# A change to a kernel

A Trainium2 kernel in raw Bass. Each change is traced through the code before it is run; then its result is given, and at the end why.

## The inputs

From the reference program:

~~~python
kernel_name = 'mk_sandwich_d2_jaxref_r4_7f4602'
~~~

The reference program's inputs, by name, type and shape:

~~~text
L0_attn_x: float32 [8, 512, 256]
L0_attn_ln1_w: float32 [256]
L0_attn_ln1_b: float32 [256]
L0_attn_Wqk: float32 [64, 256]
L0_attn_bqk: float32 [64]
L0_attn_Wv: float32 [512, 256]
L0_attn_bv: float32 [512]
L0_attn_Wg: float32 [512, 256]
L0_attn_bg: float32 [512]
L0_attn_Wo: float32 [256, 512]
L0_attn_bo: float32 [256]
L0_attn_ln2_w: float32 [256]
L0_attn_ln2_b: float32 [256]
L0_attn_gamma: float32 [4, 64]
L0_attn_beta: float32 [4, 64]
L0_attn_pos_emb: float32 [65]
L0_ffn_W_r: float32 [256, 256]
L0_ffn_W_k: float32 [256, 256]
L0_ffn_W_v: float32 [256, 256]
L0_ffn_mu_r: float32 [256]
L0_ffn_mu_k: float32 [256]
L1_attn_w_qkv: float32 [768, 256]
L1_attn_wq_map: float32 [16, 16]
L1_attn_bq_map: float32 [16]
L1_attn_wk_map: float32 [16, 16]
L1_attn_bk_map: float32 [16]
L1_attn_w_out: float32 [256, 256]
L1_ffn_wg: float32 [256, 8]
L1_ffn_w1: float32 [8, 256, 512]
L1_ffn_w3: float32 [8, 256, 512]
L1_ffn_w2: float32 [8, 512, 256]
~~~

## The kernel

This version passes the check below. Parts that the changes do not touch are left out, as marked.

~~~python
import numpy as np
from contextlib import ExitStack
import concourse.bass as bass
from concourse import mybir
F32 = mybir.dt.float32
F32R = mybir.dt.float32r
BF16 = mybir.dt.bfloat16
I32 = mybir.dt.int32
ALU = mybir.AluOpType
ACT = mybir.ActivationFunctionType
AX = mybir.AxisListType
B, T, D = 8, 512, 256
P = 128
TT = T // P
# ... lines 15 to 24 left out
NE, CAP, HID = 8, 1024, 512
class Steps:
# ... lines 27 to 31 left out
    def did(self, ins):
        ins.then_inc(self.sem, 1)
        self.count += 1
# ... lines 35 to 39 left out
    def loop(self, lo, hi, body, per):
        first = self.count
        with self.eng.Fori(lo, hi) as i:
            self.reg, self.per, self.lo = i, per, lo
            body(i)
        assert self.count - first == per, (self.count - first, per)
        self.reg, self.count = None, first + per * (hi - lo)
def tile_of(x, b, t):
    return x[:, bass.ds(b * (TT * D) + t * D, D)]
def batch_of(x, b):
    return x[:, bass.ds(b * (TT * D), TT * D)]
class Norm:
# ... lines 52 to 64 left out
    def stats(self, nc, steps, tiles, var_ready, twice=False, minus=False):
        for t in range(len(tiles)):
            steps.did(nc.vector.bn_stats(self.st[:, t, :], tiles[t]))
        steps.settle()
        steps.did(nc.vector.tensor_tensor(self.dif[:, :], self.st[:, :, 1], self.st[:, :, 4], ALU.subtract))
        steps.did(nc.vector.tensor_tensor(self.sum[:, :], self.st[:, :, 1], self.st[:, :, 4], ALU.add))
        steps.did(nc.vector.tensor_tensor(self.cv[:, :], self.st[:, :, 2], self.st[:, :, 5], ALU.add))
        steps.settle()
        steps.did(nc.vector.tensor_tensor(self.sq[:, :], self.dif[:, :], self.dif[:, :], ALU.mult))
        steps.did(nc.vector.tensor_scalar(self.mean[:, :], self.sum[:, :], -0.5 if minus else 0.5, None, ALU.mult))
        steps.settle()
        steps.did(nc.vector.scalar_tensor_tensor(out=self.v[:, :], in0=self.sq[:, :], scalar=D / 4.0,
                                                 in1=self.cv[:, :], op0=ALU.mult, op1=ALU.add))
        steps.settle()
        a, e = (1 + EPS, EPS * EPS) if twice else (1.0, EPS)
        nc.vector.tensor_scalar(self.var[:, :], self.v[:, :], a / D, e, ALU.mult, ALU.add).then_inc(var_ready, 1)
    STATS_STEPS = TT + 6
    def root(self, pool, rstd_ready):
        pool.tensor_tensor(self.rstd[:, :], self.var[:, :], self.mhalf[:, :], ALU.pow).then_inc(rstd_ready, 1)
    def root_shift(self, pool, rstd_ready, at, shift_ready):
        self.root(pool, rstd_ready)
        pool.wait_ge(rstd_ready, at)
# ... lines 87 to 89 left out
    def apply(self, nc, out, in_, t):
        return nc.vector.tensor_scalar(out, in_, self.mean[:, t:t + 1], self.rstd[:, t:t + 1],
                                       ALU.subtract, ALU.mult)
def gau_layer(nc, s, w):
    x, nm, bank, ident = s.x, s.norm, s.bank, s.ident
    with ExitStack() as ctx:
# ... lines 96 to 129 left out
        zn = sb("zn", [P, TT, D])
# ... lines 131 to 137 left out
        var_ready, rstd_ready = sem("var_ready"), sem("rstd_ready")
# ... lines 139 to 148 left out
        def _(sp):
            sp.dma_start(batch_of(x, 0), w["x"][0]).then_inc(x_first, 16)
# ... lines 151 to 162 left out
            for b in range(1, B):
                sp.dma_start(batch_of(x, b), w["x"][b]).then_inc(x_rest, 16)
            sp.wait_ge(dve_step, Norm.STATS_STEPS + 3)
            sp.dma_start(rel_dram, rel_row[0, :]).then_inc(rel_out, 16)
            sp.wait_ge(rel_out, 16)
            for g in range(2):
                sp.dma_start(rel_flip[g * GROUP:(g + 1) * GROUP, :],
                             bass.AP(tensor=rel_dram.tensor, offset=0, ap=[[1, GROUP], [1, GROUP]])).then_inc(rel_in, 16)
        W_EARLY, W_LATE, W_ROWS = 16 * 7, 16 * 5, 16 * 6
        @block.gpsimd
        def _(pool):
            pool.memset(nm.mhalf[:, :], -0.5).then_inc(fill, 1)
            pool.memset(s.norm2.mhalf[:, :], -0.5).then_inc(fill, 1)
# ... lines 176 to 178 left out
            pool.wait_ge(var_ready, 1)
            nm.root(pool, rstd_ready)
            def rest(b, at):
                pool.wait_ge(var_ready, at)
                nm.root(pool, rstd_ready)
                pool.wait_ge(zn_ready, TT * b + TT)
                pool.tensor_tensor(wz[:, :, :], zn[:, :, :], ln2[:, 0:1, :].to_broadcast([P, TT, D]), ALU.mult)\
                    .then_inc(wz_ready, 1)
                pool.wait_ge(var_ready, at + 1)
                nm.root(pool, rstd_ready)
            def body(b, first=False, last=False):
                for j in (1, 0):
                    pool.wait_ge(lin_ready, 2 * b + 2 - j)
                    pool.tensor_tensor(lcos[:, j, :], lin[:, j, :], cos[:, :], ALU.mult).then_inc(lcos_ready, 1)
                if not first:
                    rest(b - 1, 3 * b)
                if not last:
                    pool.wait_ge(var_ready, 3 * b + 2)
                    nm.root(pool, rstd_ready)
            body(0, first=True)
            with pool.Fori(1, B - 1) as b:
# ... lines 200 to 203 left out
        def _(act):
# ... lines 205 to 218 left out
            def body(b, last=False):
                act.wait_ge(qk_done, b + 1)
                nc.scalar.activation(sT[:, :], bank[2][:, :], ACT.Silu, bias=bqk[:, :]).then_inc(s_ready, 1)
                for t in range(TT):
                    act.wait_ge(v_biased, TT * b + t + 1)
                    nc.scalar.activation(v[:, t, :], v[:, t, :], ACT.Silu).then_inc(v_ready, 1)
                for e in range(EC):
                    if e == 3:
                        act.wait_ge(kv_done, b + 1)
                        nc.scalar.activation(kv[QK:P, :], bank[7][QK:P, :], ACT.Copy, scale=1.0 / T).then_inc(kv_ready, 1)
                    if e == 2:
                        act.wait_ge(kT_done, b + 1)
                        nc.scalar.activation(k_tok[:, :, :], bank[7][:, :].rearrange("p (t n) -> p t n", t=TT),
                                             ACT.Copy).then_inc(k_ready, 1)
                    act.wait_ge(g_done, EC * b + e + 1)
                    nc.scalar.activation(gT[:, e, :], bank[5 + e % 2][:, :], ACT.Silu, bias=bg[:, e:e + 1])\
                        .then_inc(g_ready, 1)
                if not last:
                    move_xn(b + 1)
            nc.scalar.preload_act_table(ACT.Silu)
            move_xn(0)
            with act.Fori(0, B - 1) as b:
# ... lines 241 to 243 left out
        def _(dve):
            steps = s.steps.on(dve)
            def front_stats(b):
                nm.stats(nc, steps, [tile_of(x, b, t) for t in range(TT)], var_ready, twice=True)
            def front_norm(b, at):
                dve.wait_ge(rstd_ready, at)
                for t in range(TT):
                    nm.apply(nc, z[:, t * D:(t + 1) * D], tile_of(x, b, t), t).then_inc(z_ready, 1)
            def rest_stats(b):
                dve.wait_ge(y_moved, TT // 2 * (b + 1))
                nm.stats(nc, steps, [y[:, t, :] for t in range(TT)], var_ready)
            def rest_norm(at):
                dve.wait_ge(rstd_ready, at)
                for t in range(TT):
                    nm.apply(nc, zn[:, t, :], y[:, t, :], t).then_inc(zn_ready, 1)
            def rest_affine(b):
                dve.wait_ge(wz_ready, b + 1)
                steps.did(nc.vector.tensor_tensor(y[:, :, :], wz[:, :, :], ln2[:, 1:2, :].to_broadcast([P, TT, D]), ALU.add))
                steps.settle()
                nm.stats(nc, steps, [y[:, t, :] for t in range(TT)], var_ready)
            def rest_add(b, at):
                dve.wait_ge(rstd_ready, at)
                for t in range(TT):
                    steps.did(nm.apply(nc, zn[:, t, :], y[:, t, :], t))
                steps.settle()
                steps.did(nc.vector.tensor_tensor(batch_of(x, b), batch_of(x, b),
                                                  zn[:, :, :].rearrange("p t c -> p (t c)"), ALU.add))
            REST = 2 * Norm.STATS_STEPS + TT + 2
            def body(b, first=False, last=False):
                dve.wait_ge(s_ready, b + 1)
                for j in (1, 0):
                    nc.vector.tensor_scalar(lin[:, j, :], sT[:, :], gamma[:, j:j + 1], beta[:, j:j + 1],
                                            ALU.mult, ALU.add).then_inc(lin_ready, 1)
                for t in range(TT):
                    dve.wait_ge(v_done, TT * b + t + 1)
                    nc.vector.tensor_tensor(v[:, t, :], bank[5 + t % 2][:, :], bv_row[:, :], ALU.add)\
# ... lines 280 to 287 left out
                for i, j in enumerate((1, 0)):
                    dve.wait_ge(lcos_ready, 2 * b + i + 1)
                    nc.vector.tensor_tensor(rope[:, j, :], lcos[:, j, :], lsin[:, j, :], ALU.add).then_inc(rope_ready, 1)
# ... lines 291 to 295 left out
                for g in range(2):
                    rows = slice(g * GROUP, (g + 1) * GROUP)
                    steps.did(nc.vector.scalar_tensor_tensor(
                        out=sim[rows, :, :], in0=bank[2][rows, :].rearrange("p (t i) -> p t i", t=TT)[:, :, rows],
                        scalar=1.0 / GROUP, in1=rel[rows, :, :].to_broadcast([GROUP, TT, GROUP]), op0=ALU.mult, op1=ALU.add))
# ... lines 301 to 315 left out
                for i in range(TT // 2):
                    dve.wait_ge(y_done, TT // 2 * b + i + 1)
                    nc.vector.tensor_tensor(y[:, 2 * i:2 * i + 2, :], bank[5 + i][:, :].rearrange("p (t c) -> p t c", t=2),
                                            bo_row[:, :].rearrange("p (a c) -> p a c", a=1).to_broadcast([P, 2, D]),
                                            ALU.add).then_inc(y_moved, 1)
            BODY = 4 + Norm.STATS_STEPS + REST
# ... lines 322 to 335 left out
            steps.loop(1, B - 1, body, BODY)
# ... lines 337 to 342 left out
        def _(pe):
# ... lines 344 to 419 left out
            with pe.Fori(0, B - 1) as b:
                body(b)
            body(B - 1, final=True)
def mix_layer(nc, s, w):
    x, nm, nm2, bank, ident = s.x, s.norm, s.norm2, s.bank, s.ident
    with ExitStack() as ctx:
# ... lines 426 to 437 left out
        zn = sb("zn", [P, TT, D])
        w_in, fill = sem("w_in"), sem("fill")
        var_ready, rstd_ready = sem("var_ready"), sem("rstd_ready")
# ... lines 441 to 455 left out
        def _(pool):
            pool.memset(zT[:, :, 0:1], 0.0).then_inc(fill, 1)
            pool.wait_ge(fill, 1)
            def root_z(b):
                pool.wait_ge(var_ready, b + 1)
                nm.root(pool, rstd_ready)
            def body(b, last=False):
                if not last:
                    root_z(b + 1)
                for m in range(KC):
                    pool.wait_ge(k_ready, KC * b + m + 1)
                    pool.tensor_tensor(kaT[:, m, :], kT[:, m, :], kT[:, m, :], ALU.mult).then_inc(ka_ready, 1)
                pool.wait_ge(yvar_ready, b + 1)
                nm2.root_shift(pool, yrstd_ready, b + 1, yshift_ready)
            root_z(0)
            with pool.Fori(0, B - 1) as b:
# ... lines 472 to 474 left out
        def _(act):
# ... lines 476 to 479 left out
            def body(b, first=False, last=False):
                if not first:
                    norm_y(b - 1)
                for m in range(KC):
                    act.wait_ge(k_done, KC * b + m + 1)
                    nc.scalar.activation(kT[:, m, :], bank[2 + m][:, :], ACT.Relu).then_inc(k_ready, 1)
                for i in range(TT // 2):
                    act.wait_ge(r_done, TT // 2 * b + i + 1)
                    if not first:
                        act.wait_ge(y_ready, TT // 2 * b)
                    nc.scalar.activation(r[:, 2 * i:2 * i + 2, :], bank[4 + i][:, :].rearrange("p (t c) -> p t c", t=2),
                                         ACT.Sigmoid).then_inc(r_ready, 1)
                if not last:
                    move_zT(b + 1)
            def norm_y(b):
                act.wait_ge(yshift_ready, b + 1)
                for t in range(TT):
                    nm2.scaled(nc, zn[:, t, :], y[:, t, :], t).then_inc(zn_ready, 1)
# ... lines 498 to 500 left out
            with act.Fori(1, B - 1) as b:
# ... lines 502 to 505 left out
        def _(dve):
            steps = s.steps.on(dve)
            def front_stats(b):
                nm.stats(nc, steps, [tile_of(x, b, t) for t in range(TT)], var_ready)
            def front_norm(b):
                dve.wait_ge(rstd_ready, b + 1)
                for t in range(TT):
                    nm.apply(nc, z[:, t * D:(t + 1) * D], tile_of(x, b, t), t).then_inc(z_ready, 1)
            def shift(b):
# ... lines 515 to 518 left out
                for i, (dst, ready) in enumerate(((xkT, xk_ready), (xrT, xr_ready))):
                    for k in range(KC):
                        nc.vector.scalar_tensor_tensor(out=dst[:, k, :], in0=dT[:, k, :], scalar=mu[:, 1 - i, k:k + 1],
                                                       in1=zT[:, k, 0:T], op0=ALU.mult, op1=ALU.add).then_inc(ready, 1)
            def gate(b):
# ... lines 524 to 529 left out
                nm2.stats(nc, steps, [y[:, t, :] for t in range(TT)], yvar_ready, minus=True)
            def rest(b):
                dve.wait_ge(zn_ready, TT * b + TT)
                nc.vector.tensor_tensor(batch_of(x, b), batch_of(x, b),
                                        zn[:, :, :].rearrange("p t c -> p (t c)"), ALU.add).then_inc(sum_ready, 1)
            def body(b, first=False, last=False):
                if not last:
                    front_stats(b + 1)
                    front_norm(b + 1)
                if not first:
                    rest(b - 1)
                if not last:
                    shift(b + 1)
                gate(b)
# ... lines 544 to 549 left out
            steps.loop(1, B - 1, body, KC + 2 * Norm.STATS_STEPS)
# ... lines 551 to 553 left out
        def _(pe):
# ... lines 555 to 561 left out
            def body(b, first=False, last=False):
                pe.wait_ge(xk_ready, KC * b + KC)
                for m in range(KC):
                    for k in range(KC):
                        mm = nc.tensor.matmul(bank[2 + m][:, :], wk[:, k, m * P:(m + 1) * P], xkT[:, k, :],
                                              start=k == 0, stop=k == KC - 1)
                    mm.then_inc(k_done, 1)
                pe.wait_ge(xr_ready, KC * b + KC)
                for t in range(TT):
                    for k in range(KC):
                        mm = nc.tensor.matmul(bank[4 + t // 2][:, (t % 2) * D:(t % 2 + 1) * D],
                                              xrT[:, k, t * P:(t + 1) * P], wr[:, k, :], start=k == 0, stop=k == KC - 1)
                    if t % 2:
                        mm.then_inc(r_done, 1)
                if not last:
                    trans_z(b + 1)
                pe.wait_ge(ka_ready, KC * b + KC)
                if not first:
                    pe.wait_ge(y_ready, TT // 2 * b)
                for t in range(TT):
                    for m in range(KC):
                        mm = nc.tensor.matmul(bank[6 + t // 2][:, (t % 2) * D:(t % 2 + 1) * D],
                                              kaT[:, m, t * P:(t + 1) * P], wv[:, m, :], start=m == 0, stop=m == KC - 1)
                    if t % 2:
                        mm.then_inc(kv_done, 1)
# ... lines 587 to 589 left out
            with pe.Fori(1, B - 1) as b:
                body(b)
            body(B - 1, last=True)
def hedgehog_layer(nc, s, w):
    x, nm, bank, ident = s.x, s.norm, s.bank, s.ident
    NF = 2 * HEADS * 2 * HD
    QW = NF // 2
    with ExitStack() as ctx:
# ... lines 598 to 621 left out
        zn = sb("zn", [P, TT, D])
# ... lines 623 to 625 left out
        var_ready, rstd_ready = sem("var_ready"), sem("rstd_ready")
# ... lines 627 to 650 left out
        def _(pool):
# ... lines 652 to 655 left out
            pool.wait_ge(var_ready, 1)
            nm.root(pool, rstd_ready)
# ... lines 658 to 664 left out
            def body(b, first=False, last=False):
                for t in range(TT):
                    g = TT * b + t
                    if not (last and t == TT - 1):
                        args(g + 1)
                    for i in range(HPC // 2):
                        pool.wait_ge(odd_moved, HPC // 2 * g + i + 1)
                        pool.tensor_tensor(att[:, 2 * i + 1, :, :], att[:, 2 * i + 1, :, :],
                                           causal[:, :, :].to_broadcast([P, FC, P]), ALU.mult).then_inc(odd_ready, 1)
                    if t == 0 and not last:
                        pool.wait_ge(var_ready, 2 * b + (2 if first else 1))
                        nm.root(pool, rstd_ready)
                    if t == 1 and not first:
                        pool.wait_ge(var_ready, 2 * b + (1 if last else 2))
                        nm.root(pool, rstd_ready)
            args(0)
            body(0, first=True)
            with pool.Fori(1, B - 1) as b:
                body(b)
            body(B - 1, last=True)
            pool.wait_ge(var_ready, 2 * B)
            nm.root(pool, rstd_ready)
        @block.scalar
        def _(act):
# ... lines 689 to 711 left out
            def body(b, first=False, last=False):
                for t in range(TT):
                    g = TT * b + t
                    nxt = not (last and t == TT - 1)
                    if not (first and t < 2):
                        move_o(g - 2, (t - 2) % TT, b)
                    for i, dst in enumerate((qT, kT)):
                        act.wait_ge(fT_done, 2 * g + i + 1)
                        copy(dst[:, :], bank[i][:, :], fT_ready)
                    if nxt:
                        move_v(g + 1, (t + 1) % 2)
                    for i in range(HPC // 2):
                        act.wait_ge(sc_done, HPC * g + 2 * i + 2)
                        copy(att[:, 2 * i + 1, :, :], bank[5][:, :].rearrange("p (c i) -> p c i", c=FC), odd_moved)
                        if i == 0 and nxt:
                            exps(g + 1)
                    if t == 2 and not last:
                        move_zT(b + 1)
                    move_yu(g)
                    if not (first and t == 0):
                        move_yT(g - 1)
# ... lines 733 to 740 left out
            with act.Fori(1, B - 1) as b:
# ... lines 742 to 747 left out
        def _(dve):
            steps = s.steps.on(dve)
            def front_stats(b):
                nm.stats(nc, steps, [tile_of(x, b, t) for t in range(TT)], var_ready)
            def front_norm(b, at):
                dve.wait_ge(rstd_ready, at)
                for t in range(TT):
                    nm.apply(nc, z[:, t * D:(t + 1) * D], tile_of(x, b, t), t).then_inc(z_ready, 1)
            def rest_stats(b):
                dve.wait_ge(o_ready, TT * b + TT)
                nm.stats(nc, steps, [o[:, t, :] for t in range(TT)], var_ready)
            def rest_norm(b, at):
                dve.wait_ge(rstd_ready, at)
                for t in range(TT):
                    nm.apply(nc, zn[:, t, :], o[:, t, :], t).then_inc(o_read, 1)
            def rest_add(b):
                dve.wait_ge(o_read, TT * b + TT)
                steps.did(nc.vector.tensor_tensor(batch_of(x, b), batch_of(x, b),
                                                  zn[:, :, :].rearrange("p t c -> p (t c)"), ALU.add))
            def project(g):
                dve.wait_ge(p_done, g + 1)
                nc.vector.tensor_tensor(p[:, :, :].rearrange("p (m h) e -> p m h e", m=2),
                                        bank[2][:, :].rearrange("p (m h e) -> p m h e", m=2, h=HEADS),
                                        bias[:, :, :, :].to_broadcast([P, 2, HEADS, HD]), ALU.add).then_inc(p_ready, 1)
# ... lines 772 to 774 left out
            def softmax(g, par):
                dve.wait_ge(exp_ready, g + 1)
                e = ex[:, :, :, :].rearrange("p h s e -> p (h s) e")
                steps.did(nc.vector.tensor_reduce(tot[:, :, 0], e, AX.X, ALU.add))
# ... lines 779 to 792 left out
            def body(b, first=False, last=False):
                for t in range(TT):
# ... lines 795 to 819 left out
                    for r in range(HPC):
                        rs, cs = slice(r * 2 * HD, (r + 1) * 2 * HD), slice(r * VW, (r + 1) * VW)
                        block_r = state[rs, :, r * 2 * HD:r * 2 * HD + VW]
                        if t < TT - 1:
                            nc.vector.tensor_tensor(block_r, block_r, b_st[rs, 0:HEADS * VW].rearrange(
                                "p (c n) -> p c n", c=FC)[:, :, cs], ALU.add).then_inc(st_ready, 1)
# ... lines 826 to 833 left out
            BODY = TT * 4 + 1 + 2 * Norm.STATS_STEPS
            dve.wait_ge(fill, 3)
            body(0, first=True)
            steps.loop(1, B - 1, body, BODY)
# ... lines 838 to 843 left out
        def _(pe):
# ... lines 845 to 956 left out
            with pe.Fori(1, B - 1) as b:
# ... lines 958 to 966 left out
BLK = CAP // P
BITS = 30
ROUNDS = BITS // 2
def route(nc, s, w):
    x, norms, bank, ident = s.x, (s.norm, s.norm2), s.bank, s.ident
    GE = G_TILES * NE
    with ExitStack() as ctx:
# ... lines 974 to 985 left out
        unit = sb("unit", [P, ROUNDS])
        next_cand = sb("next_cand", [P, ROUNDS * 3], I32)
# ... lines 988 to 990 left out
        inc, low, cand = sb("inc", [P, 1], I32), sb("low", [P, 1], I32), sb("cand", [P, 3], I32)
# ... lines 992 to 1009 left out
        pair = sb("pair", [P, NE, 2, BLK])
        w_in, c_in, fill = sem("w_in"), sem("c_in"), sem("fill")
        var_ready, rstd_ready, z_ready = sem("var_ready"), sem("rstd_ready"), sem("z_ready")
# ... lines 1013 to 1023 left out
        acc_rows = s.acc_dram.rearrange("(g p) c -> p g c", p=P)
        @block.sync
        def _(sp):
# ... lines 1027 to 1033 left out
            with sp.Fori(0, B // 2) as i:
                for par in range(2):
                    b = 2 * i + par
                    sp.wait_ge(z_ready, TT * b + TT)
                    sp.dma_start(z_rows[:, bass.ds(TT * b, TT), 0:D], z[:, par, :].rearrange("p (t c) -> p t c", t=TT))\
                        .then_inc(z_out[par], 16)
                    sp.dma_start(acc_rows[:, bass.ds(TT * b, TT), :], zeros[:, :].rearrange("p (t c) -> p t c", t=TT))\
# ... lines 1041 to 1048 left out
        def _(pool):
            pool.memset(zeros[:, :], 0.0).then_inc(fill, 1)
            with pool.Fori(0, B // 2) as i:
                for par in range(2):
                    pool.wait_ge(var_ready, 2 * i + par + 1)
                    norms[par].root(pool, rstd_ready)
# ... lines 1055 to 1063 left out
        def _(act):
            nc.scalar.preload_act_table(ACT.Exp)
            with act.Fori(0, B) as b:
# ... lines 1067 to 1077 left out
                nc.scalar.activation(hot_lo[:, e % 2, G_TILES - LATE:G_TILES, :], off[:, e % 2, :, :], ACT.Relu,
                                     bias=1.0, scale=-1.0).then_inc(hot_late, 1)
        @block.vector
        def _(dve):
            steps = s.steps.on(dve)
            def stats(b, par):
                norms[par].stats(nc, steps, [tile_of(x, b, t) for t in range(TT)], var_ready)
            def norm(i, par):
                b = 2 * i + par
                dve.wait_ge(rstd_ready, b + 1)
                dve.wait_ge(z_out[par], 16 * i)
                dve.wait_ge(zT_done, 2 * KC * i)
                for t in range(TT):
                    norms[par].apply(nc, z[:, par, t * D:(t + 1) * D], tile_of(x, b, t), t).then_inc(z_ready, 1)
            def norm_pair(i, last=False):
                stats(2 * i + 1, 1)
                norm(i, 0)
                if not last:
                    stats(2 * i + 2, 0)
                norm(i, 1)
            stats(0, 0)
            steps.loop(0, B // 2 - 1, norm_pair, 2 * Norm.STATS_STEPS)
            norm_pair(B // 2 - 1, last=True)
            logits = bank[2][:, 0:GE].rearrange("p (g e) -> p g e", e=NE)
            wide = [P, G_TILES, NE]
            dve.wait_ge(logits_done, B)
            steps.did(nc.vector.tensor_reduce(top[:, :, 0], logits, AX.X, ALU.max))
            steps.settle()
            nc.vector.tensor_tensor(score[:, :, :], logits, top[:, :, :].to_broadcast(wide), ALU.subtract).then_inc(shifted, 1)
            dve.wait_ge(exp_ready, 1)
            steps.did(nc.vector.tensor_reduce(esum[:, :, 0], score[:, :, :], AX.X, ALU.add))
            steps.settle()
            steps.did(nc.vector.reciprocal(rsum[:, :, :], esum[:, :, :]))
            steps.settle()
            nc.vector.tensor_tensor(score[:, :, :], score[:, :, :], rsum[:, :, :].to_broadcast(wide), ALU.mult)\
                .then_inc(score_ready, 1)
            dve.wait_ge(score_ready, 1)
# ... lines 1115 to 1120 stand in the diff
            steps.did(nc.vector.tensor_copy(cols[:, :], bank[0][:, 0:2 * P]))
            steps.settle()
            def search(i):
# ... lines 1124 to 1129 stand in the diff
                steps.settle()
                steps.did(nc.vector.tensor_tensor(inc[:, :], hits[:, :], unit[:, bass.ds(i, 1)], ALU.mult))
                steps.settle()
                steps.did(nc.vector.scalar_tensor_tensor(out=cand[:, :], in0=next_cand[:, bass.ds(3 * i, 3)],
# ... lines 1134 to 1141 stand in the diff
            tall = [P, NE, G_TILES]
            edge = bank[1][:, 0:NE].rearrange("p (e a) -> p e a", a=1).to_broadcast(tall)
            steps.did(nc.vector.tensor_tensor(flag[:, :, :], by_exp[:, :, :], edge, ALU.is_gt))
            nc.vector.tensor_tensor(take[:, :, :], by_exp[:, :, :], edge, ALU.is_equal).then_inc(flags_ready, 1)
            steps.settle()
            with nc.allow_low_precision(reason="counts up to 32 are exact in bfloat16"):
                nc.vector.tensor_reduce(above[:, :], flag[:, :, :], AX.X, ALU.add).then_inc(aside_ready, 1)
            dve.wait_ge(aside_done, 3)
            steps.did(nc.vector.tensor_scalar(need[:, :, 0], bank[3][:, NE:2 * NE], -1.0, float(CAP), ALU.mult, ALU.add))
            def ranks(n, out):
                dve.wait_ge(ranks_done, n)
                steps.did(nc.vector.tensor_copy(total[:, :], bank[5][:, 0:GE]))
                steps.settle()
                steps.did(nc.vector.tensor_tensor_scan(upto[:, :], carry_on[:, :], total[:, :], 0.0, ALU.mult, ALU.add))
                steps.settle()
                steps.did(nc.vector.tensor_tensor(upto[:, :], upto[:, :], total[:, :], ALU.subtract))
                steps.settle()
                steps.did(nc.vector.tensor_tensor(out, bank[4][:, 0:GE], upto[:, :], ALU.add))
                steps.settle()
            ranks(1, rank[:, :])
            steps.did(nc.vector.tensor_tensor(chosen[:, :, :], rank[:, :].rearrange("p (e g) -> p e g", e=NE),
                                              need[:, :, :].to_broadcast(tall), ALU.is_lt))
            steps.settle()
            steps.did(nc.vector.tensor_tensor(take[:, :, :], chosen[:, :, :], take[:, :, :], ALU.mult))
            steps.settle()
            nc.vector.tensor_tensor(chosen[:, :, :], flag[:, :, :], take[:, :, :], ALU.add).then_inc(flags_ready, 1)
            ranks(2, slot[:, :])
            steps.did(nc.vector.tensor_scalar(lo_i[:, :], slot[:, :], P - 1, None, ALU.bitwise_and))
            steps.did(nc.vector.tensor_scalar(hi_i[:, :], slot[:, :], P.bit_length() - 1, None, ALU.logical_shift_right))
            steps.settle()
            nc.vector.scalar_tensor_tensor(out=lo[:, :], in0=lo_i[:, :], scalar=1.0,
                                           in1=chosen[:, :, :].rearrange("p e g -> p (e g)"),
                                           op0=ALU.add, op1=ALU.mult).then_inc(lo_ready, 1)
            steps.did(nc.vector.tensor_copy(hi[:, :, 0], hi_i[:, :]))
            steps.settle()
            steps.did(nc.vector.tensor_tensor(hot_hi[:, :, :], hi[:, :, :].to_broadcast([P, GE, BLK]),
                                              hi_row[:, :, :].to_broadcast([P, GE, BLK]), ALU.is_equal))
# ... lines 1179 to 1183 left out
            with dve.Fori(0, NE // 2) as i:
                for par in range(2):
                    for g in range(G_TILES - LATE):
                        if g == 0:
                            dve.wait_ge(hot_used[par], i)
                        hot = nc.vector.tensor_scalar(hot_lo[:, par, g, :], lo_row[:, :],
                                                      lo[:, bass.ds((2 * i + par) * G_TILES + g, 1)], None, ALU.is_equal)
# ... lines 1191 to 1194 left out
            steps.did(nc.vector.tensor_copy(pair[:, :, :, :], bank[6][:, 0:NE * 2 * BLK]
                                            .rearrange("p (e a h) -> p e a h", e=NE, a=2)))
            steps.settle()
            steps.did(nc.vector.scalar_tensor_tensor(out=s.token[:, :, :], in0=pair[:, :, 0, :], scalar=float(P),
                                                     in1=pair[:, :, 1, :], op0=ALU.mult, op1=ALU.add))
            steps.settle()
        @block.tensor
        def _(pe):
            pe.wait_ge(w_in, 16)
            with pe.Fori(0, B // 2) as i:
                for par in range(2):
# ... lines 1206 to 1213 left out
                    for t in range(TT):
                        for k in range(KC):
                            last = nc.tensor.matmul(bank[2][:, bass.ds((TT * b + t) * NE, NE)], zT[:, k, t * P:(t + 1) * P],
# ... lines 1217 to 1225 left out
            with pe.Fori(0, ROUNDS) as i:
# ... lines 1227 to 1239 left out
            flat = number[:, :, :, :].rearrange("p n a h -> p (n a h)")
            with pe.Fori(0, NE // 2) as i:
                for par in range(2):
                    for g in range(G_TILES):
# ... lines 1244 to 1247 left out
                        last = nc.tensor.matmul(bank[6][:, bass.ds((2 * i + par) * W, W)], hot_lo[:, par, g, :],
                                                flat[:, bass.ds(((2 * i + par) * G_TILES + g) * W, W)],
                                                start=g == 0, stop=g == G_TILES - 1)
                    last.then_inc(hot_used[par], 1)
def experts(nc, s, w):
# ... lines 1253 to 1255 left out
    with ExitStack() as ctx:
# ... lines 1257 to 1281 left out
        def each(eng, body):
            with eng.Fori(0, NE // 2 - 1) as i:
# ... lines 1284 to 1288 left out
        def _(sp):
            def load(e):
                for at, src in ((W1, w["w1"]), (W3, w["w3"]), (W2, w["w2"])):
                    n = src.shape[2]
                    sp.dma_start(raw[:, at:at + KC * HID].rearrange("p (k n) -> p k n", n=n),
                                 src[bass.ds(e, 1), :, :].rearrange("a (k p) n -> p (a k) n", p=P)).then_inc(w_in, 16)
            load(0)
            with sp.Fori(1, NE) as e:
                sp.wait_ge(wl_ready, WC * e)
                load(e)
        @block.gpsimd
        def _(pool):
            TICKS = 3 + NO
            def wait_ahead(sem, value, e, n):
                pool.wait_ge(ticked, TICKS * e + n)
                pool.wait_ge(sem, value)
                pool.tensor_tensor(tick[:, :], nil[:, :], nil[:, :], ALU.add).then_inc(ticked, 1)
            def gather(e, par, i):
                for j in range(BLK):
                    pool.indirect_dma_start(got[:, par, j, :], None, s.z_dram, bass.IndirectOffsetOnAxis(
# ... lines 1309 to 1314 left out
            def body(e, par, i, last):
                if not last:
                    wait_ahead(rT_done, NT * e + NT, e, 0)
                    wait_ahead(mine_ready, e + 2, e, 1)
                    gather(e + 1, 1 - par, i)
                    split(e + 1, 1 - par)
                n = 0 if last else 2
                wait_ahead(added, ADDS * e, e, n)
                for j in range(BLK):
                    if j % 2 == 0:
                        wait_ahead(o_ready, NO * e + j // 2 + 1, e, n + 1 + j // 2)
                    pool.indirect_dma_start(s.acc_dram, bass.IndirectOffsetOnAxis(ap=mine[par][:, j:j + 1], axis=0),
                                            o[:, j, :], None, compute_op=ALU.add).then_inc(added, 16)
# ... lines 1328 to 1353 left out
            def body(e, par, i, last):
                for q in range(NH):
                    act.wait_ge(h1_done, NH * e + q + 1)
                    nc.scalar.activation(gate[:, q % 2, :], bank[2 + q % 2][:, :], ACT.Silu).then_inc(gate_ready, 1)
                    if q > 0:
                        high(e, q - 1)
                    if not last and q >= NH - WC:
                        if q == NH - WC:
                            act.wait_ge(w_in, 48 * (e + 2))
                        split(e + 1, 1 - par, q - (NH - WC))
                high(e, NH - 1)
                move_o(e, 0)
                if not last:
                    move_rT(e + 1)
                move_o(e, 1)
# ... lines 1369 to 1375 left out
        def _(dve):
            def name(e, par):
                nc.vector.tensor_scalar(mine[par][:, :], s.token[:, bass.ds(e, 1), :].rearrange("p a h -> p (a h)"),
                                        0.0, None, ALU.add).then_inc(mine_ready, 1)
            def scale(e, par, i):
                dve.wait_ge(gathered[par], ADDS * (i + 1))
                for j in range(BLK):
                    row = got[:, par, :, :].rearrange("p b c -> p (b c)")
                    nc.vector.tensor_scalar(got[:, par, j, 0:D], got[:, par, j, 0:D], row[:, bass.ds(j * ZW + D + e, 1)],
                                            None, ALU.mult).then_inc(scaled, 1)
            def low(e, q):
# ... lines 1387 to 1395 left out
            def body(e, par, i, last):
                for q in range(NH):
                    if q == HC and not last:
                        dve.wait_ge(added, ADDS * e)
                        name(e + 1, 1 - par)
                    dve.wait_ge(h3_done, NH * e + q + 1)
                    dve.wait_ge(gate_ready, NH * e + q + 1)
                    if q > 1:
                        dve.wait_ge(hl_ready, NH * e + q - 1)
                    nc.vector.tensor_tensor(h[:, q % 2, :], bank[4 + q % 2][:, :], gate[:, q % 2, :], ALU.mult)\
                        .then_inc(h_ready, 1)
                    if q > 0:
                        low(e, q - 1)
                low(e, NH - 1)
                if not last:
                    scale(e + 1, 1 - par, i + par)
                    low_rT(e + 1)
# ... lines 1413 to 1417 left out
        def _(pe):
# ... lines 1419 to 1423 left out
                        last = nc.tensor.transpose(bank[n][:, j * P:(j + 1) * P],
                                                   got[:, par, half * BLK // 2 + j, k * P:(k + 1) * P], ident[:, :])
                    last.then_inc(rT_done, 1)
            def product(out, stationary, moving, first, last):
                (sh, sl), (mh, ml) = stationary, moving
                nc.tensor.matmul(out, sl, mh, start=first, stop=False)
                nc.tensor.matmul(out, sh, ml, start=False, stop=False)
                return nc.tensor.matmul(out, sh, mh, start=False, stop=last)
            def out(e, par, half):
                for j in range(BLK // 2):
                    if j % 2 == 0:
                        pe.wait_ge(o_ready, NO * e + (j // 2 + 1 if half else 0))
                    for c in range(HC):
                        last = product(bank[6 + j // 2][:, (j % 2) * D:(j % 2 + 1) * D],
                                       [a[:, half, c, j * P:(j + 1) * P] for a in (hh, hl)],
                                       [a[:, par, W2 + c * D:W2 + (c + 1) * D] for a in (wh, wl)], c == 0, c == HC - 1)
                    if j % 2:
                        last.then_inc(o_done, 1)
            def body(e, par, i, last):
                pe.wait_ge(wl_ready, WC * (e + 1))
                pe.wait_ge(rl_ready, NT * e + NT)
                for q in range(NH):
                    half, c = q // HC, q % HC
                    for at, b0, done, free in ((W1, 2, h1_done, gate_ready), (W3, 4, h3_done, h_ready)):
                        pe.wait_ge(free, NH * e + max(q - 1, 0))
                        for k in range(KC):
                            col = at + k * HID + c * P
                            mm = product(bank[b0 + q % 2][:, :], [a[:, par, col:col + P] for a in (wh, wl)],
                                         [a[:, k, half * T:(half + 1) * T] for a in (rh, rl)], k == 0, k == KC - 1)
                        mm.then_inc(done, 1)
                pe.wait_ge(hl_ready, NH * e + HC)
                out(e, par, 0)
                if not last:
                    pe.wait_ge(gate_ready, NH * e + NH)
                    trans(e + 1, 1 - par)
                pe.wait_ge(hl_ready, NH * e + NH)
                out(e, par, 1)
# ... lines 1461 to 1467 stand in the diff
        y = sb("y", [P, 2, TT, D])
        zn = sb("zn", [P, 2, TT, D])
        y_in, x_out = [sem("y_in0"), sem("y_in1")], [sem("x_out0"), sem("x_out1")]
        var_ready, rstd_ready, y_read, x_ready = (sem(n) for n in ("var_ready", "rstd_ready", "y_read", "x_ready"))
        block = ctx.enter_context(nc.Block())
        acc_rows = s.acc_dram.rearrange("(g p) c -> p g c", p=P)
        out_rows = out.rearrange("b (t p) c -> p (b t) c", p=P)
        @block.sync
        def _(sp):
            with sp.Fori(0, B // 2) as i:
                for par in range(2):
                    sp.wait_ge(y_read, TT * 2 * i)
                    sp.dma_start(y[:, par, :, :], acc_rows[:, bass.ds(TT * (2 * i + par), TT), :]).then_inc(y_in[par], 16)
        @block.scalar
        def _(act):
            with act.Fori(0, B // 2) as i:
                for par in range(2):
                    act.wait_ge(x_ready, 2 * i + par + 1)
                    act.dma_start(out_rows[:, bass.ds(TT * (2 * i + par), TT), :], zn[:, par, :, :]).then_inc(x_out[par], 16)
            act.wait_ge(x_out[0], 16 * B // 2)
# ... lines 1488 to 1512 stand in the diff
    w = dict(ins)
    pos = np.arange(T, dtype=np.float32)
    freq = (np.float32(10000.0) ** (-np.arange(QK // 2, dtype=np.float32) / np.float32(QK // 2))).astype(np.float32)
    angle = (pos[:, None] * freq[None, :]).astype(np.float32)
    turn = np.zeros((P, P), np.float32)
    for i in range(P):
        if i % QK < QK // 2:
            turn[i + QK // 2, i] = -1.0
        else:
            turn[i - QK // 2, i] = 1.0
    for name, a in (("ident", np.eye(P)), ("turn", turn), ("cos", np.tile(np.cos(angle).T, (4, 1))),
                    ("sin", np.tile(np.sin(angle).T, (4, 1))), ("causal", np.triu(np.ones((P, P)))),
                    ("hi_row", np.tile(np.arange(BLK), (P, 1))),
                    ("tile_no", np.tile(np.arange(G_TILES), (P, NE))), ("lane_no", np.arange(P)[:, None]),
                    ("carry_on", np.tile(np.arange(G_TILES) > 0, (P, NE))),
                    ("unit", np.tile(4.0 ** np.arange(ROUNDS - 1, -1, -1), (P, 1)))):
        w[name] = nc.inline_tensor(np.ascontiguousarray(a, dtype=np.float32), "const_" + name).ap()
    half = mybir.dt.np(BF16)
    for name, a, dt in (("ones", np.ones((P, P)), half), ("below", np.triu(np.ones((P, P)), 1), half),
                        ("lo_row", np.tile(np.arange(1, P + 1), (P, 1)), half),
                        ("same", np.tile(np.eye(NE), (P // NE, P // NE)), half),
                        ("next_cand", np.tile(((4 ** np.arange(ROUNDS - 1, -1, -1) // 4)[:, None]
                                               * np.arange(1, 4)).reshape(-1), (P, 1)), np.int32)):
        w[name] = nc.inline_tensor(np.ascontiguousarray(a.astype(dt)), "const_" + name).ap()
    with ExitStack() as ctx:
        s = Shared()
        sb = lambda n, shape, d=F32: ctx.enter_context(nc.sbuf_tensor(n, shape, d))
        s.x = sb("x", [P, B * TT * D])
        s.ident = sb("ident", [P, P])
        s.token = sb("token", [P, NE, BLK])
        s.z_dram = nc.dram_tensor("z_dram", (NTOK, ZW), F32, kind="Internal").ap()
        s.acc_dram = nc.dram_tensor("acc_dram", (NTOK, D), F32, kind="Internal").ap()
        s.steps = Steps(ctx.enter_context(nc.semaphore("dve_step")))
        s.norm, s.norm2 = Norm(sb), Norm(sb, "_2")
        s.bank = [ctx.enter_context(nc.psum_tensor(f"bank{i}", [P, 512], F32)) for i in range(8)]
        gau_layer(nc, s, w)
# ... lines 1549 to 1585 left out
~~~

## The check

Each version is built for the chip and then run in the instruction-level simulator with its race detector on. The run must end, and the outputs must be finite and agree with the reference within bounds. A version can fail by a data race, a semaphore race, a deadlock, NaN or inf, wrong values, a read of memory that it has not written, or a refusal by the build. The simulator fills memory that was never written with NaN and refuses most reads of bytes that still belong to an earlier tile. The race detector takes semaphore waits and drains, with what follows from them, as order. Queue order serves between TensorE's matmuls and transposes, except in the row-tile case below; on another engine it does not order a compute instruction's write after an earlier compute instruction's read, whatever the distance. It also counts as data races, when nothing orders them, two engines on one PSUM bank and 32-partition quadrant, reads included; two matmuls from different row tiles of one tiling mode into one bank and quadrant; and two Pool instructions in which different Q7 cores both read or both write the same 16 partitions, the cores being counted from each operand's start partition. A wait on an engine's compute instruction covers its earlier compute instructions. Most reads of SBUF or PSUM bytes last written under another tensor's name are refused, padding included.

## Change 1, to the kernel above

~~~diff
--- before.py
+++ after.py
@@ -1115,6 +1115,7 @@
             steps.did(nc.vector.tensor_copy(by_exp[:, :, :], score[:, :, :].rearrange("p g e -> p e g")))
             dve.wait_ge(c_in, C_IN)
             steps.did(nc.vector.memset(low[:, :], 0))
+            steps.did(nc.vector.memset(inc[:, :], 0))
             for j in range(3):
                 steps.did(nc.vector.memset(cand[:, j:j + 1], (j + 1) << (BITS - 2)))
             dve.wait_ge(aside_done, 1)
@@ -1124,6 +1125,7 @@
                 for j in range(3):
                     nc.vector.tensor_scalar(met[:, j, :], cols[:, :], cand[:, j:j + 1].bitcast(F32), None, ALU.is_ge, ALU.add,
                                             accum_out=part[:, j:j + 1]).then_inc(part_ready, 1)
+                steps.did(nc.vector.tensor_tensor(low[:, :], low[:, :], inc[:, :], ALU.bitwise_or))
                 dve.wait_ge(count_done, i + 1)
                 steps.did(nc.vector.tensor_scalar(hit[:, :], bank[3][:, 0:3], float(CAP), None, ALU.is_ge, ALU.add,
                                                   accum_out=hits[:, :]))
@@ -1134,8 +1136,9 @@
                                                          scalar=low[:, :], in1=inc[:, :].to_broadcast([P, 3]),
                                                          op0=ALU.bitwise_or, op1=ALU.bitwise_or))
                 steps.settle()
-                steps.did(nc.vector.tensor_tensor(low[:, :], low[:, :], inc[:, :], ALU.bitwise_or))
-            steps.loop(0, ROUNDS, search, 4)
+            UNROLL = 3
+            steps.loop(0, ROUNDS // UNROLL, lambda i: [search(UNROLL * i + k) for k in range(UNROLL)], 4 * UNROLL)
+            steps.did(nc.vector.tensor_tensor(low[:, :], low[:, :], inc[:, :], ALU.bitwise_or))
             steps.settle()
             nc.vector.tensor_copy(low_wide[:, :], low[:, :].bitcast(F32).to_broadcast([P, P])).then_inc(aside_ready, 1)
             dve.wait_ge(aside_done, 2)
@@ -1461,7 +1464,7 @@
             trans(0, 0)
             each(pe, body)
 def close(nc, s, w, out):
-    x, nm = s.x, s.norm
+    x, norms = s.x, (s.norm, s.norm2)
     with ExitStack() as ctx:
         sb = lambda n, shape, d=F32: ctx.enter_context(nc.sbuf_tensor("cl_" + n, shape, d))
         sem = lambda n: ctx.enter_context(nc.semaphore("cl_" + n))
@@ -1488,25 +1491,38 @@
             act.wait_ge(x_out[1], 16 * B // 2)
         @block.gpsimd
         def _(pool):
-            with pool.Fori(0, B) as b:
-                pool.wait_ge(var_ready, b + 1)
-                nm.root(pool, rstd_ready)
+            with pool.Fori(0, B // 2) as i:
+                for par in range(2):
+                    pool.wait_ge(var_ready, 2 * i + par + 1)
+                    norms[par].root(pool, rstd_ready)
         @block.vector
         def _(dve):
             steps = s.steps.on(dve)
-            def body(i):
-                for par in range(2):
-                    b = 2 * i + par
-                    dve.wait_ge(y_in[par], 16 * i + 16)
-                    nm.stats(nc, steps, [y[:, par, t, :] for t in range(TT)], var_ready)
-                    dve.wait_ge(x_out[par], 16 * i)
-                    dve.wait_ge(rstd_ready, b + 1)
-                    for t in range(TT):
-                        nm.apply(nc, zn[:, par, t, :], y[:, par, t, :], t).then_inc(y_read, 1)
-                    dve.wait_ge(y_read, TT * b + TT)
-                    flat = zn[:, par, :, :].rearrange("p t c -> p (t c)")
-                    nc.vector.tensor_tensor(flat, flat, batch_of(x, b), ALU.add).then_inc(x_ready, 1)
-            steps.loop(0, B // 2, body, 2 * Norm.STATS_STEPS)
+            def stats(i, par):
+                dve.wait_ge(y_in[par], 16 * i + 16)
+                norms[par].stats(nc, steps, [y[:, par, t, :] for t in range(TT)], var_ready)
+            def norm(i, par):
+                b = 2 * i + par
+                dve.wait_ge(x_out[par], 16 * i)
+                dve.wait_ge(rstd_ready, b + 1)
+                for t in range(TT):
+                    norms[par].apply(nc, zn[:, par, t, :], y[:, par, t, :], t).then_inc(y_read, 1)
+            def add(i, par):
+                b = 2 * i + par
+                dve.wait_ge(y_read, TT * b + TT)
+                flat = zn[:, par, :, :].rearrange("p t c -> p (t c)")
+                nc.vector.tensor_tensor(flat, flat, batch_of(x, b), ALU.add).then_inc(x_ready, 1)
+            def pair(i, last=False):
+                stats(i, 1)
+                norm(i, 0)
+                add(i, 0)
+                if not last:
+                    stats(i + 1, 0)
+                norm(i, 1)
+                add(i, 1)
+            stats(0, 0)
+            steps.loop(0, B // 2 - 1, pair, 2 * Norm.STATS_STEPS)
+            pair(B // 2 - 1, last=True)
 class Shared:
     pass
 def build(nc, ins, out):
~~~

### Trace

1. The diff, hunk by hunk.
 a. `route`, vector: adds `memset(inc[:, :], 0)` (SBUF `[P,1]` I32), counted on `dve_step`.
 b. `search`: adds `low = low | inc` after the three `met` ops and before `wait_ge(count_done, i + 1)`.
 c. End of `search`: removes the old `low | inc`. The loop becomes `ROUNDS // 3` trips of three searches with `per` 12, and one `low | inc` follows the loop.
 d. `close`: `nm` becomes `norms = (s.norm, s.norm2)`.
 e. `close`, Pool: the `Fori(0, B)` becomes pairs using `norms[par].root`.
 f. `close`, vector: `body` is split into `stats`, `norm` and `add`, reordered as a software pipeline. It touches `y`, `zn`, `y_in`, `x_out`, `var_ready`, `rstd_ready`, `y_read` and `x_ready`.

2. Hunk a: is `inc` written before its first read? The memset is counted like the ones on `low` and `cand`. The printed `steps.did(nc.vector.tensor_copy(cols...))` followed by `steps.settle()` stands between it and the loop, so the zero has landed before the first `low | inc`. The dtype and shape match those of `low`, which is memset the same way. Closed.

3. Hunk b, values. Round 0: `low` = 0 | 0. Then `hit`, settle, `inc` = inc0, settle, and `cand` = next_cand | low(0) | inc0. Round 1: `low` = inc0, and `cand` uses low(inc0) | inc1. The old code ran `low |= inc` after `cand`, so `cand` of round 1 also used low = inc0. Round 14 leaves `low` without inc14, and the added line after the loop ors it in. The values agree.

4. Hunk b, order. Could the new `low | inc` still be reading `inc` when the new `inc` is written? The Trainium skill (VectorE: DVE Perf Modes) says that pipeline drain does not make a same-engine dependency safe, so a wait is needed. The `steps.settle()` after `hit` waits for a count that includes `low | inc`, and the `inc` write comes after it. The `cand` read of `low` is behind the same settle. The read of `inc` at the start of the next round is behind the settle after `cand`. The line after the loop is also behind that last settle, and a settle precedes the `low_wide` copy.

5. Hunk c, counts and indices. The counted ops in one search are `low`, `hit`, `inc` and `cand`: 4, so 12 per trip, which meets the assertion in `loop`. ROUNDS = 15 and 15 // 3 = 5 trips, so rounds 0 to 14 are covered. The last trip is i = 4, with indices 12, 13 and 14. `bass.ds(3 * i, 3)` ends at 42 to 44 of 45. `count_done` is awaited at 1 to 15, as before, and the PE loop keeps `Fori(0, ROUNDS)`. The nested affine index has the form of `(2 * i + par) * G_TILES + g`, already used. Nothing is wrong here.

6. Hunks d and e. `norm2.mhalf` is filled in `gau_layer` by `pool.memset(s.norm2.mhalf[:, :], -0.5)`. Pool waits `var_ready` at 2i + par + 1, that is 1, 2, ..., 8, and takes norms 0, 1, 0, 1. The vector side must produce stats in batch order. `stats(0,0)`, then `stats(i,1)` and `stats(i+1,0)`, give batches 0, 1, 2, ..., 7, which matches. `rstd_ready` is awaited at b + 1, each from the root of that batch. Is `norms[0].var` overwritten before its root has read it? `stats(i+1, 0)` follows `norm(i, 0)`, which has waited for `rstd_ready` >= 2i + 1. Ordered.

7. Hunk f, step counts. `stats` gives 10 counted ops, twice per `pair`, and the loop is given `2 * Norm.STATS_STEPS`. The assertion holds. The loop covers i = 0, 1, 2 and `pair(3, last=True)` the rest.

8. Hunk f against the unchanged load queue. The sync block is printed between the two hunks: `sp.wait_ge(y_read, TT * 2 * i)`, then the load of `y[:, par]` with `.then_inc(y_in[par], 16)`. Trip i = 0 waits for 0 and issues batches 0 and 1, so `y_in[0]` and `y_in[1]` each reach 16. Trip i = 1 waits for `y_read` >= 8 before it loads batch 2 into `y[:, 0]`. Does the reordered vector stream reach 8 in time?

9. Vector stream by hand. `stats(0, 0)` waits `y_in[0]` >= 16: met. `pair(0)`: `stats(0, 1)` waits `y_in[1]` >= 16: met. `norm(0, 0)` waits `x_out[0]` >= 0 and `rstd_ready` >= 1, both met, and its four applies bring `y_read` to 4. `add(0, 0)` waits `y_read` >= TT * 0 + TT = 4, met, and raises `x_ready` to 1. Then `stats(1, 0)` waits `y_in[0]` >= 16 * 1 + 16 = 32.
 `y_in[0]` is 16. The second 16 comes only from SP's trip i = 1, which needs `y_read` >= 8. `y_read` is 4, and the next four increments belong to `norm(0, 1)`, which stands after `stats(1, 0)` on the same vector queue. The vector queue waits for SP and SP waits for the vector queue.

10. Is there another source for either semaphore? `y_read` is incremented only in `norm`, and `y_in` only by the SP loads. Pool can finish roots 1 and 2 and then waits for `var_ready` 3. The Activation queue stores batch 0 and then waits for `x_ready` 2. Neither touches `y_in` or `y_read`. In the old order batch 1 was normalised before batch 2's stats were awaited, so 8 was reached. Timing cannot change this: the values at the stop are fixed.

11. Other places in `close`. `zn[:, 0]` is rewritten only after `x_out[0]` >= 16i, and each `add` waits for its applies. No race is met before the stop: batches 0 and 1 have separate halves of `y` and separate norm buffers.

12. Weighing. The search rewrite closes in both values and order. The pipeline in `close` asks for batch 2 before batch 1 has been released, while the loader releases by pairs. The stop occurs on every schedule, at `stats(1, 0)` in the first loop trip, with `y_in[0]` = 16 against 32 and `y_read` = 4 against 8. The forecast is a deadlock.

Verdict before the run: it deadlocks (chance of passing: 2 in 100).

### Result

The version deadlocked.

~~~text
DeadlockException: Deadlock detected!
simulate(): machine quiescent with 10 timeline(s) still parked — deadlock:
  Core 0: DVE waits for SP, SP waits for DVE.
  The program has branches, so an instruction said to be still to come may never run.
  Core 0: DVE is stuck at I-7628 (BNStats, kernel.py:67): cl_y_in0 (Sem246) is 16 and must be >= 32. SP I-7481 (DMACopy, kernel.py:1483) adds 16 on each pass of its loop, and SP is stuck in that loop at I-7989.
  Core 0: SP is stuck at I-7989 (FusedRegOps, just before kernel.py:1483): cl_y_read (Sem252) is 4 and must be >= 8. DVE I-7605 (TensorScalarPtr, kernel.py:91) adds 1 on each pass of its loop, and DVE is stuck in that loop at I-7628; 15 more instructions would add to it.
  Core 0: PE is stuck at I-7712 (EventSemaphore): barrier_Pool_Activation_PE_DVE_SP_release (Sem97) is 0 and must be >= 1. PL I-7719 (EventSemaphore) would add 4, but comes 8 instructions after I-7539, where PL is stuck.
  Core 0: PL is stuck at I-7539 (TensorTensor, kernel.py:83): cl_var_ready (Sem250) is 2 and must be >= 3. DVE I-7598 (TensorScalarPtr, kernel.py:80) adds 1 on each 
~~~

## Trying a fix

Step 9 found this fault. DVE is stuck in `stats(1, 0)` with `cl_y_in0` at 16 against 32, and SP with `cl_y_read` at 4 against 8. A repair must release each half of `y` separately, one batch after its own last use, keeping the pipeline.

~~~diff
--- before.py
+++ after.py
@@ -1478,8 +1478,12 @@
         @block.sync
         def _(sp):
-            with sp.Fori(0, B // 2) as i:
+            def load(b, par):
+                sp.dma_start(y[:, par, :, :], acc_rows[:, bass.ds(TT * b, TT), :]).then_inc(y_in[par], 16)
+            load(0, 0)
+            load(1, 1)
+            with sp.Fori(1, B // 2) as i:
                 for par in range(2):
-                    sp.wait_ge(y_read, TT * 2 * i)
-                    sp.dma_start(y[:, par, :, :], acc_rows[:, bass.ds(TT * (2 * i + par), TT), :]).then_inc(y_in[par], 16)
+                    sp.wait_ge(y_read, TT * (2 * i + par) - TT)
+                    load(2 * i + par, par)
         @block.scalar
         def _(act):
~~~

Batch 2 now loads at `y_read` 4, which `norm(0, 0)` supplies before `stats(1, 0)`; batch 3 loads at 8, and so on to 28 for batch 7. The first two loads stand outside the loop, so no wait value is negative. Each later apply follows the `y_read` wait in `add`, which keeps the counts ordered. The risk left is a fault in the later trips of `close`, which the deadlock hid, or wrong values from `route`. Chance of passing: 92 in 100.

The patched version passed the check.

The pass confirms that releasing each half of `y` separately ends the deadlock; the patched version was not run on a chip. It cures the fault and keeps the pipeline. No run tested a hunk alone. Two slips: batch 7 waits for 4 * 7 - 4 = 24, not "28"; and a half is free at its last apply, not "one batch after its own last use".

## Why change 1 failed

The rule that decides the case comes from the code: each engine's missing increments stood behind its own wait on the other engine. Before the change, batch 1 was applied before the wait for batch 2, so a release by pairs was harmless. A chip would hang too (not run): the Trainium skill (Debugging Trainium Hangs) lists an unsatisfiable set of semaphore waits as a cause.

The trace in hindsight. The forecast of a deadlock was right. Steps 9 and 10 decided it and hold: step 9 found the two waits that block each other, and step 10 found no other source for either semaphore. Recounted against the code, the 10 counted steps per `stats`, 12 per search trip, 5 trips and the root order 0, 1, 0, 1 also hold.

Step 4 quotes the skill too broadly: that page warns of a same-engine read after a write. The write of `inc` after its read falls under the check's own rule on queue order.

The deadlock in `close` did not by itself prove the search rewrite of steps 2 to 5. The patched version passed with that rewrite and the split norm buffers of step 6 in place, which agrees with those steps but tests neither alone. Steps 2 and 4 take `steps.settle()` as a wait for all counted work; its body is not printed, so that reading is an inference, which the pass agrees with.

To carry over. When a consumer loop is software-pipelined so that it asks for item b + 1 before releasing item b, recompute the loader's release waits with real numbers: a loader that waits for a whole pair can need increments that stand behind the consumer's own wait.
